# A change to a kernel

A Trainium2 kernel in Tile for eight cores. Each change is traced through the code before it is run; then its result is given, and at the end why.

## The inputs

From the reference program:

~~~python
kernel_name = 'mk_prb_d1_jaxref_r8_367c42'
_drawn_inputs = setup_float32
def setup_float32(seed: int=0):
    np.random.seed(seed)
    _w = jnp.asarray
    def _L0_attn_setup():
        import jax, jax.numpy as jnp
        import numpy as np
        EMBED_DIM = 128
        NUM_HEADS = 16
        D_K = EMBED_DIM // NUM_HEADS
        B, T = (4, 256)
        key = jax.random.key(0)
        k_x, k_wqkv, k_wo = jax.random.split(key, 3)
        x = jax.random.normal(k_x, (B, T, EMBED_DIM), dtype=jnp.float32)
        std = np.sqrt(2.0 / EMBED_DIM).astype(np.float32)
        W_qkv = jax.random.normal(k_wqkv, (EMBED_DIM, 3 * EMBED_DIM), dtype=jnp.float32) * std
        b_qkv = jnp.zeros((3 * EMBED_DIM,), dtype=jnp.float32)
        W_o = jax.random.normal(k_wo, (EMBED_DIM, EMBED_DIM), dtype=jnp.float32) * std
        b_o = jnp.zeros((EMBED_DIM,), dtype=jnp.float32)
        return {'x': x, 'W_qkv': W_qkv, 'b_qkv': b_qkv, 'W_o': W_o, 'b_o': b_o}
    _L0_attn_in = _L0_attn_setup()
    def _L0_ffn_setup():
        import jax, jax.numpy as jnp
        import numpy as np
        B, S, D, F, E, K = (2, 256, 128, 256, 8, 2)
        key = jax.random.key(0)
        ks = jax.random.split(key, 5)
        scale = 0.02
        return {'x': jax.random.normal(ks[0], (B, S, D), dtype=jnp.float32), 'Wg': jax.random.normal(ks[1], (E, D), dtype=jnp.float32) * scale, 'W1': jax.random.normal(ks[2], (E, F, D), dtype=jnp.float32) * scale, 'W2': jax.random.normal(ks[3], (E, F, D), dtype=jnp.float32) * scale, 'W3': jax.random.normal(ks[4], (E, D, F), dtype=jnp.float32) * scale}
    _L0_ffn_in = _L0_ffn_setup()
    _d = {'L0_attn_x': _L0_attn_in['x'], 'L0_attn_W_qkv': _L0_attn_in['W_qkv'], 'L0_attn_b_qkv': _L0_attn_in['b_qkv'], 'L0_attn_W_o': _L0_attn_in['W_o'], 'L0_attn_b_o': _L0_attn_in['b_o'], 'L0_ffn_Wg': _L0_ffn_in['Wg'], 'L0_ffn_W1': _L0_ffn_in['W1'], 'L0_ffn_W2': _L0_ffn_in['W2'], 'L0_ffn_W3': _L0_ffn_in['W3']}
    _x0 = _d['L0_attn_x']
    _d['L0_attn_x'] = jax.random.normal(jax.random.fold_in(jax.random.key(0), 1), (4, 512, 128), dtype=_x0.dtype)
    del _x0
    return _d
def setup_float32(seed=0):
    import zlib
    import numpy as np
    out = dict(_drawn_inputs(seed))
    spreads = {'L0_attn_b_qkv': (0.0, 0.1), 'L0_attn_b_o': (0.0, 0.345)}
    factors = {'L0_ffn_Wg': 8.0, 'L0_ffn_W1': 8.0, 'L0_ffn_W2': 8.0, 'L0_ffn_W3': 8.0}
    for name, (base, spread) in spreads.items():
        noise = np.random.default_rng([zlib.crc32(name.encode()), seed]).standard_normal(out[name].shape)
        drawn = base * np.exp(spread * noise) if base else spread * noise
        out[name] = jnp.asarray(drawn.astype(out[name].dtype))
    for name, factor in factors.items():
        out[name] = (out[name] * factor).astype(out[name].dtype)
    return out
def setup_inputs():
    return {k: jnp.asarray(v).astype(jnp.bfloat16) for k, v in setup_float32(0).items()}
~~~

## The kernel

This version passes the check below. Lines that stand in the diff are not repeated here, as marked.

~~~python
import ml_dtypes
import numpy as np
import concourse.bass as bass
from concourse import mybir
from concourse.kernels.custom_comms.operand import get_peer_info
from concourse.libnrt import ArmIdentity, TRN2_NUM_CORES_PER_NODE
BF = mybir.dt.bfloat16
F32 = mybir.dt.float32
I32 = mybir.dt.int32
ACT = mybir.ActivationFunctionType
ALU = mybir.AluOpType
AX = mybir.AxisListType
ENG = mybir.EngineType
T, D, H, DK, E, F = 512, 128, 16, 8, 8, 256
NEG = -1.0e30
SCALE = float(DK) ** -0.5
SUM_LO, SUM_HI = 1.0e-18, 1.0e18
N_ARMS = 4 * TRN2_NUM_CORES_PER_NODE
def input_shard_spec():
    return {"L0_attn_x": (("core_a", "core_b"), None, None)}
def _rank0_of(arm):
    chip = int(arm) // 8 * 8
    for k in range(chip, chip + 8):
        other = ArmIdentity(k, n=N_ARMS)
        if other.logical % 8 == 0:
            return other.pa
# ... lines 27 to 51 stand in the diff
    x = ins["L0_attn_x"]
    wqkv, bqkv = ins["L0_attn_W_qkv"], ins["L0_attn_b_qkv"]
    wo, bo = ins["L0_attn_W_o"], ins["L0_attn_b_o"]
    wg, w1, w2, w3 = ins["L0_ffn_Wg"], ins["L0_ffn_W1"], ins["L0_ffn_W2"], ins["L0_ffn_W3"]
    out = outs[0]
    cb_np, hmx_np, tri_np = _constants()
    cb_d = nc.inline_tensor(cb_np.astype(ml_dtypes.bfloat16), name="const_cb")
    hmx_d = nc.inline_tensor(hmx_np.astype(ml_dtypes.bfloat16), name="const_hm")
    tri_d = nc.inline_tensor(tri_np.astype(ml_dtypes.bfloat16), name="const_tri")
    with (
        tc.sbuf_pool(name="sb", bufs=1) as sb,
        tc.psum_pool(name="ps", bufs=2) as ps,
        tc.psum_pool(name="ms", bufs=3) as ms,
# ... lines 65 to 82 stand in the diff
        w1_sb = sb.tile([128, E, 2, D], BF, name="w1_sb")
        w3_sb = sb.tile([128, E, F], BF, name="w3_sb")
# ... lines 85 to 107 stand in the diff
        av = ps1.tile([128, 2, H, DK + 1], F32, name="av")
        av0 = nc.tensor.matmul(
            av[:].rearrange("p a h d -> p (a h d)"), lhsT=zero[:, 0:128], rhs=zero[:, 0:288],
            start=True, stop=False, skip_group_check=True,
# ... lines 112 to 180 stand in the diff
                mybir.DependencyInfo(mybir.DependencyClass.NoSync, mybir.DependencyReason.DATA),
                reason="psum group order",
            )
        def accumulate(dst, first, lhsT, rhs):
            m = nc.tensor.matmul(dst, lhsT=lhsT, rhs=rhs, start=False, stop=False, skip_group_check=True)
            after(m, first)
        def attend(a, j):
            for h in range(H):
                accumulate(
                    av[:, a, h, :], av0, P[:, j, h, 2 * a : 2 * a + 2, :].rearrange("p t i -> p (t i)"),
                    vaug[:, j, h, :],
                )
        rs = sb.tile([128, 2, H], F32, name="rs")
        at = sb.tile([128, 2, H, DK], BF, name="at")
        good = sb.tile([128, 2, H], BF, name="good")
        def normalize(a):
            nc.vector.reciprocal(rs[:, a, :], av[:, a, :, DK])
# ... lines 198 to 205 stand in the diff
            atp = ms.tile([128, 2, 128], BF, name="atp", tag="ms")
            for a in range(2):
                nc.tensor.transpose(atp[:, a, :], at[:, a, :, :].rearrange("p h d -> p (h d)"), ident)
            nc.vector.tensor_copy(atT[:], atp[:])
            yo = ms.tile([128, 2, D], F32, name="yo", tag="ms")
            for a in range(2):
                nc.tensor.matmul(yo[:, a, :], lhsT=ones[0:1, :], rhs=bo_sb[:], start=True, stop=False)
                nc.tensor.matmul(yo[:, a, :], lhsT=bv[:], rhs=wo_sb[:], start=False, stop=False)
                nc.tensor.matmul(yo[:, a, :], lhsT=atT[:, a, :], rhs=wo_sb[:], start=False, stop=True)
            nc.vector.tensor_tensor(xr[:], yo[:], xo[:], op=ALU.add)
# ... lines 216 to 278 stand in the diff
            for n in range(2):
                for a in range(2):
                    e = 2 * pair + n
                    nc.tensor.matmul(
# ... lines 283 to 290 stand in the diff
                for s in range(2):
# ... lines 292 to 366 stand in the diff
        with tc.If(count < 2 * H * 128):
            with tc.For_i(0, 8, 1) as hh:
                qs = sb.tile([128, 256], BF, name="qs")
                nc.vector.tensor_copy(
                    qs[:].unsqueeze(1), QE[:, bass.ds(hh, 1), :, :].rearrange("p h t i -> p h (t i)")
                )
                for g in range(2):
                    rows = slice(64 * g, 64 * g + 64)
                    for a in range(2):
                        n = 2 * a + 2
                        sf = ps.tile([128, 2, 256], F32, name="sf", tag="sc")
                        nc.tensor.matmul(
                            sf[:, 0 : a + 1].rearrange("q a k -> q (a k)"),
                            lhsT=qs[rows, 128 * a : 128 * a + 128],
                            rhs=KT[rows, 0 : 256 * (a + 1)], start=True, stop=True,
                        )
                        sm = sb.tile([128, 2, 256], F32, name="sm", tag="sm")
                        if a:
                            nc.vector.tensor_copy(sm[:, 0, :], sf[:, 0, :])
                        nc.vector.tensor_tensor(
                            sm[:, a, :].unsqueeze(1), sf[:, a, :].unsqueeze(1),
                            tri[:, bass.ds(par, 1), :], op=ALU.add,
                        )
                        mx = sb.tile([128, 1], F32, name="mx", tag="mx")
                        nc.vector.tensor_reduce(
                            mx[:], sm[:, 0 : a + 1, :].rearrange("q a k -> q (a k)"), axis=AX.X, op=ALU.max
                        )
                        nc.vector.tensor_scalar(mx[:], mx[:], -SCALE, None, op0=ALU.mult)
                        pf = sb.tile([128, 512], BF, name="pf", tag="pf")
                        nc.scalar.activation(
                            pf[:, 0 : 256 * (a + 1)],
                            sm[:, 0 : a + 1, :].rearrange("q a k -> q (a k)"), ACT.Exp, scale=SCALE, bias=mx[:],
                        )
                        pt = ps.tile([128, 4, 128], BF, name="pt", tag="sc")
                        for j in range(n):
                            nc.tensor.transpose(pt[:, j, :], pf[:, 128 * j : 128 * j + 128], ident)
                        pts = sb.tile([128, 4, 128], BF, name="pts", tag="pts")
                        nc.vector.tensor_copy(pts[:, 0:n, :], pt[:, 0:n, :])
                        avf = ps.tile([128, DK + 1], F32, name="avf", tag="sc")
                        for j in range(n):
                            nc.tensor.matmul(
                                avf[:], lhsT=pts[:, j, :],
                                rhs=vaug[:, j, bass.ds(hh + 8 * g, 1), :].rearrange("p h d -> p (h d)"),
                                start=j == 0, stop=j == n - 1,
                            )
                        rf = sb.tile([128, 1], F32, name="rf", tag="rf")
                        nc.vector.reciprocal(rf[:], avf[:, DK : DK + 1])
                        nc.vector.tensor_scalar(
                            at[:, a, bass.ds(hh + 8 * g, 1), :].rearrange("p h d -> p (h d)"), avf[:, 0:DK], rf[:],
                            None, op0=ALU.mult,
                        )
            project()
        o = sb.tile([128, 2, D], BF, name="o")
        nc.vector.tensor_tensor(o[:], acc[:], xr[:], op=ALU.add)
        with tc.collective(
            replica_groups=[list(range(8))], shared_outs=[recv[:]], sems=1
        ) as cc:
            (arrived,) = cc.sems
            for arm in tc.SwitchCoreId([ENG.Pool], n=N_ARMS):
                rank = arm.logical % 8
                if rank:
                    dst = _rank0_of(arm)
                    peer = get_peer_info(arm.pa, dst)
                    for a in range(2):
                        cc.remote_dma(
                            recv[:, rank // 2, a, rank % 2, :], o[:, a, :], remote_sem=arrived,
                            pid=peer.peer_pid, routing_id=peer.peer_routing_id,
                            dma_engine_mask=peer.peer_dma_mask,
                        )
                else:
                    total = 0
                    for k in range(int(arm) // 8 * 8, int(arm) // 8 * 8 + 8):
                        if k != int(arm):
                            total += 2 * get_peer_info(ArmIdentity(k, n=N_ARMS).pa, arm.pa).peer_dma_mask.bit_count()
                    cc.wait_entry_barrier(synchronizes=[recv[:]])
                    cc.wait_inc(arrived, total, acquire=[recv[:]])
        ov = out.rearrange("b (a q p) d -> q b a p d", a=2, p=2)
        nc.sync.dma_start(out=ov[:, 0, :, 0, :], in_=o[:])
        nc.scalar.dma_start(out=ov[:, 0, :, 1, :], in_=recv[:, 0, :, 1, :])
        nc.sync.dma_start(
            out=ov[:, 1:4].rearrange("q b a p d -> q (b a) (p d)"),
            in_=recv[:, 1:4].rearrange("q b a p d -> q (b a) (p d)"),
        )
~~~

## The check

Each version is built for the chip and then run in the instruction-level simulator with its race detector on. The run must end, and the outputs must be finite and agree with the reference within bounds. A version can fail by a data race, a semaphore race, a deadlock, NaN or inf, wrong values, a read of memory that it has not written, or a refusal by the build. The simulator fills memory that was never written with NaN and refuses most reads of bytes that still belong to an earlier tile. Tile gives a tile its slot at its first write; tiles of one tag take their slots in the order in which the code first writes them, while other ready work may be reordered; a deadlock over slots is found when the kernel is built.

## Change 1, to the kernel above

~~~diff
--- before.py
+++ after.py
@@ -27,25 +27,21 @@
     raise AssertionError("no rank 0 on the chip")
 def _constants():
     ident = np.eye(128, dtype=np.float32)
-    onehot = np.zeros((128, 64), np.float32)
-    onehot[np.arange(128), np.arange(128) % 64] = 1.0
     iota = np.tile(np.arange(8, dtype=np.float32), (128, 1))
     hmx = np.zeros((128, 8, 64), np.float32)
     hmx[np.arange(128), (np.arange(128) // DK) % 8, :] = 1.0
-    i = np.arange(64)[:, None, None]
-    c = np.arange(2)[None, :, None]
-    k = np.arange(64)[None, None, :]
-    masks = []
-    for p in range(2):
-        u = np.where(2 * k + c > 2 * i + p, NEG, 0.0).astype(np.float32).reshape(64, 128)
-        masks.append(np.concatenate([u, u], axis=0))
-    masks = np.stack(masks, axis=1).reshape(128, 256)
-    q = np.arange(128)[:, None, None]
-    kk = np.arange(128).reshape(1, 2, 1, 64)
-    qq, cc = q[:, :, :, None], c[:, None, :, :]
-    tri = [np.where(2 * kk + cc > 2 * qq + p, NEG, 0.0).astype(np.float32).reshape(128, 256) for p in range(2)]
-    tri = np.stack(tri, axis=1)
-    cb = np.concatenate([ident, onehot, masks, iota], axis=1)
+    c = np.arange(2)[:, None, None, None]
+    k = np.arange(64)[None, :, None, None]
+    p = np.arange(2)[None, None, :, None]
+    i = np.arange(64)[None, None, None, :]
+    keep = (2 * k + c <= 2 * i + p).astype(np.float32).reshape(128, 128)
+    q = np.arange(128)[:, None, None, None, None]
+    p = np.arange(2)[None, :, None, None, None]
+    f = np.arange(2)[None, None, :, None, None]
+    c = np.arange(2)[None, None, None, :, None]
+    k = np.arange(64)[None, None, None, None, :]
+    tri = np.where(128 * f + 2 * k + c > 2 * q + p, NEG, 0.0).astype(np.float32).reshape(128, 2, 256)
+    cb = np.concatenate([ident, keep, iota], axis=1)
     return cb, hmx, tri
 def kernel(tc, ins, outs):
     nc = tc.nc
@@ -65,18 +61,19 @@
         tc.psum_pool(name="ps1", bufs=1) as ps1,
         nc.allow_low_precision(reason="bf16 operands"),
     ):
+        order = tc.manual_schedule(engines={ENG.PE, ENG.DVE, ENG.Activation, ENG.Pool})
+        order.__enter__()
         x_sb = sb.tile([128, 2, 2, D], BF, name="x_sb")
         nc.sync.dma_start(out=x_sb[:], in_=x[0].rearrange("(a q c) d -> q a c d", a=2, c=2))
-        cbt = sb.tile([128, 456], BF, name="cbt")
+        cbt = sb.tile([128, 264], BF, name="cbt")
         nc.sync.dma_start(out=cbt[:], in_=cb_d[:, :])
-        ident, onehot = cbt[:, 0:128], cbt[:, 128:192]
-        masks, iota = cbt[:, 192:448].rearrange("q (p k) -> q p k", p=2), cbt[:, 448:456]
+        ident, iota = cbt[:, 0:128], cbt[:, 256:264]
+        keep2 = cbt[:, 128:256].rearrange("k (p i) -> k p i", p=2)
         wqkv_sb = sb.tile([128, 384], BF, name="wqkv_sb")
         nc.scalar.dma_start(out=wqkv_sb[:], in_=wqkv[:, :])
         bqv = sb.tile([128, 2], BF, name="bqv")
         nc.gpsimd.dma_start(out=bqv[:], in_=bqkv.rearrange("(s p) -> p s", s=3)[:, 0::2])
         hmx = sb.tile([128, 8, 64], BF, name="hmx")
-        nc.sync.dma_start(out=hmx[:], in_=hmx_d[:, :, :])
         wg_sb = sb.tile([8, D], BF, name="wg_sb")
         nc.gpsimd.dma_start(out=wg_sb[:], in_=wg[:, :])
         w2_sb = sb.tile([128, E, 2, D], BF, name="w2_sb")
@@ -85,23 +82,36 @@
         bo_sb = sb.tile([1, D], BF, name="bo_sb")
         wo_sb = sb.tile([128, D], BF, name="wo_sb")
         tri = sb.tile([128, 2, 256], BF, name="tri")
-        nc.sync.dma_start(out=w2_sb[:], in_=w2.rearrange("e (p s) d -> p e s d", s=2))
-        nc.sync.dma_start(out=w1_sb[:], in_=w1.rearrange("e (p s) d -> p e s d", s=2))
+        w2v = w2.rearrange("e (p s) d -> p e s d", s=2)
+        w1v = w1.rearrange("e (p s) d -> p e s d", s=2)
+        nc.sync.dma_start(out=w2_sb[:, 0:4], in_=w2v[:, 0:4])
+        nc.sync.dma_start(out=hmx[:], in_=hmx_d[:, :, :])
+        nc.sync.dma_start(out=w2_sb[:, 4:8], in_=w2v[:, 4:8])
+        nc.sync.dma_start(out=w1_sb[:], in_=w1v)
         nc.sync.dma_start(out=w3_sb[:], in_=w3.rearrange("e d f -> d e f"))
         nc.sync.dma_start(out=wo_sb[:], in_=wo[:, :])
         nc.sync.dma_start(out=bo_sb[:], in_=bo[:].rearrange("(o d) -> o d", o=1))
         nc.sync.dma_start(out=tri[:], in_=tri_d[:, :, :])
-        pid = nc.vector.partition_id()
-        par = nc.vector.snap(pid % 2, min_val=0, max_val=1)
+        nc.scalar.preload_act_table_set("natural_log_exp_and_others")
         zero = sb.tile([128, 512], BF, name="zero")
         nc.vector.memset(zero[:], 0.0)
         eps = sb.tile([128, 1], F32, name="eps")
         nc.vector.memset(eps[:], 1e-5)
         ones = sb.tile([128, 128], BF, name="ones")
         nc.vector.memset(ones[:], 1.0)
+        pid = nc.vector.partition_id()
+        par = nc.vector.snap(pid % 2, min_val=0, max_val=1)
         P = sb.tile([128, 4, H, 4, 64], BF, name="P")
         vaug = sb.tile([128, 4, H, DK + 1], BF, name="vaug")
         recv = sb.tile([128, 4, 2, 2, D], BF, name="recv")
+        bq = sb.tile([128, 1], F32, name="bq")
+        bv = sb.tile([128, 128], BF, name="bv")
+        nc.gpsimd.memset(vaug[:, :, :, DK : DK + 1], 1.0)
+        nc.gpsimd.memset(P[:, 1, :, 0, :], 0.0)
+        nc.gpsimd.tensor_copy(bq[:], bqv[:, 0:1])
+        nc.gpsimd.memset(P[:, 3, :, 2, :], 0.0)
+        nc.gpsimd.tensor_copy(bv[:], bqv[:, 1:2].to_broadcast([128, 128]))
+        nc.gpsimd.memset(recv[:], 0.0)
         warm = ps.tile([128, 2, 512], F32, name="warm", tag="sc")
         for n in range(8):
             nc.tensor.matmul(warm[:, n % 2, :], lhsT=zero[:, 0:128], rhs=zero[:], start=True, stop=True)
@@ -112,69 +122,75 @@
         )
         st = sb.tile([128, 4, 6], F32, name="st")
         mv = sb.tile([128, 2, 2, 2], F32, name="mv")
+        lnv = sb.tile([128, 2, 2], F32, name="lnv")
         rstd = sb.tile([128, 2, 2], F32, name="rstd")
         xn = sb.tile([128, 2, 2, D], BF, name="xn")
-        blocks = [(a, c) for a in range(2) for c in range(2)]
-        for a, c in blocks:
-            nc.vector.bn_stats(st[:, 2 * a + c, :], x_sb[:, a, c, :])
-        for a, c in blocks:
-            nc.vector.bn_aggr(mv[:, a, c, :], st[:, 2 * a + c, :])
-        nc.scalar.activation(rstd[:], mv[:, :, :, 1], ACT.Sqrt, bias=eps[:])
-        nc.vector.reciprocal(rstd[:], rstd[:])
-        for a, c in blocks:
-            eng = nc.gpsimd if (a, c) == (1, 1) else nc.vector
-            eng.tensor_scalar(
+        for a in range(2):
+            for c in range(2):
+                nc.vector.bn_stats(st[:, 2 * a + c, :], x_sb[:, a, c, :])
+            for c in range(2):
+                nc.vector.bn_aggr(mv[:, a, c, :], st[:, 2 * a + c, :])
+            nc.scalar.activation(lnv[:, a, :], mv[:, a, :, 1], ACT.Ln, bias=eps[:])
+            nc.scalar.activation(rstd[:, a, :], lnv[:, a, :], ACT.Exp, scale=-0.5)
+        def apply_norm(a, c):
+            nc.vector.tensor_scalar(
                 xn[:, a, c, :], x_sb[:, a, c, :], mv[:, a, c, 0:1], rstd[:, a, c : c + 1],
                 op0=ALU.subtract, op1=ALU.mult,
             )
-        nc.gpsimd.memset(vaug[:, :, :, DK : DK + 1], 1.0)
-        nc.gpsimd.memset(P[:, 1, :, 0, :], 0.0)
-        nc.gpsimd.memset(P[:, 3, :, 2, :], 0.0)
-        nc.gpsimd.memset(recv[:], 0.0)
-        xo = sb.tile([128, 2, D], BF, name="xo")
-        nc.vector.tensor_copy(xo[:].unsqueeze(2), x_sb[:, :, bass.ds(par, 1), :])
-        um = sb.tile([128, 128], BF, name="um")
-        nc.vector.tensor_copy(um[:].unsqueeze(1), masks[:, bass.ds(par, 1), :])
-        tp = ms.tile([128, 2, 2, 128], BF, name="tp", tag="ms")
-        for a, c in blocks:
-            nc.tensor.transpose(tp[:, a, c, :], xn[:, a, c, :], ident)
         xT = sb.tile([128, 4, 128], BF, name="xT")
         xoT = sb.tile([128, 2, 128], BF, name="xoT")
-        nc.vector.tensor_copy(xoT[:].unsqueeze(2), tp[:, :, bass.ds(par, 1), :])
-        nc.scalar.copy(
-            xT[:].rearrange("p (a f) (c i) -> p a f c i", a=2, c=2),
-            tp[:].rearrange("p a c (f i) -> p a f c i", f=2),
-        )
-        kq = ps.tile([128, 1024], F32, name="kq", tag="sc")
-        nc.tensor.matmul(kq[:, 512:768], lhsT=wqkv_sb[:, 0:128], rhs=xoT[:], start=True, stop=True)
-        nc.tensor.matmul(kq[:, 0:512], lhsT=wqkv_sb[:, 128:256], rhs=xT[:], start=True, stop=True)
-        bq = sb.tile([128, 1], F32, name="bq")
-        nc.gpsimd.tensor_copy(bq[:], bqv[:, 0:1])
+        tps = [ms.tile([128, 2, 128], BF, name=f"tp{a}", tag="ms") for a in range(2)]
+        def flip_x(a):
+            for c in range(2):
+                nc.tensor.transpose(tps[a][:, c, :], xn[:, a, c, :], ident)
+        def keep_x(a, copy):
+            copy(
+                xT[:, 2 * a : 2 * a + 2, :].rearrange("p f (c i) -> p f c i", c=2),
+                tps[a][:].rearrange("p c (f i) -> p f c i", f=2),
+            )
+        def own_x(a):
+            nc.vector.tensor_copy(
+                xoT[:, a, :].rearrange("p (f i) -> p f i", f=2), xT[:, 2 * a : 2 * a + 2, bass.ds(par * 64, 64)]
+            )
+        kq = ps.tile([128, 2, 512], F32, name="kq", tag="sc")
+        KT = sb.tile([128, 512], BF, name="KT")
         qT = sb.tile([128, 256], BF, name="qT")
-        nc.scalar.activation(qT[:], kq[:, 512:768], ACT.Identity, bias=bq[:])
-        KT = sb.tile([128, 512], BF, name="KT")
-        nc.vector.tensor_copy(KT[:, 0:256], kq[:, 0:256])
         QE = sb.tile([128, 8, 4, 64], BF, name="QE")
+        def mm_k(a):
+            nc.tensor.matmul(
+                kq[:, 0, 256 * a : 256 * a + 256], lhsT=wqkv_sb[:, 128:256], rhs=xT[:, 2 * a : 2 * a + 2, :],
+                start=True, stop=True,
+            )
+        def mm_q(a):
+            nc.tensor.matmul(
+                kq[:, 1, 128 * a : 128 * a + 128], lhsT=wqkv_sb[:, 0:128], rhs=xoT[:, a, :], start=True, stop=True
+            )
+        def keep_k(a):
+            nc.scalar.copy(KT[:, 256 * a : 256 * a + 256], kq[:, 0, 256 * a : 256 * a + 256])
+        def keep_q(a):
+            nc.vector.tensor_scalar(
+                qT[:, 128 * a : 128 * a + 128], kq[:, 1, 128 * a : 128 * a + 128], bq[:], None, op0=ALU.add
+            )
         def expand_q(t):
             nc.vector.tensor_tensor(
                 QE[:, :, t, :], qT[:, 64 * t : 64 * t + 64].unsqueeze(1).to_broadcast([128, 8, 64]), hmx[:],
                 op=ALU.mult,
             )
-        expand_q(0)
-        nc.scalar.copy(KT[:, 256:512], kq[:, 256:512])
+        xo = sb.tile([128, 2, D], BF, name="xo")
+        keep = sb.tile([128, 64], BF, name="keep")
+        own = sb.tile([128, 2, 2], F32, name="own")
         def scores(j, t):
             s = ps.tile([128, 2, 8, 64], F32, name="s", tag="sc")
             for g in range(2):
                 rows = slice(64 * g, 64 * g + 64)
-                if j == t:
-                    nc.tensor.matmul(
-                        s[:, g, :, :], lhsT=um[rows, :], rhs=onehot[rows, :].unsqueeze(1).to_broadcast([64, 8, 64]),
-                        start=True, stop=False,
-                    )
                 nc.tensor.matmul(
-                    s[:, g, :, :], lhsT=KT[rows, 128 * j : 128 * j + 128], rhs=QE[rows, :, t, :], start=j != t, stop=True
+                    s[:, g, :, :], lhsT=KT[rows, 128 * j : 128 * j + 128], rhs=QE[rows, :, t, :], start=True, stop=True
                 )
             nc.scalar.activation(P[:, j, :, t, :], s[:].rearrange("p g h i -> p (g h) i"), ACT.Exp, scale=SCALE)
+            if j == t:
+                nc.gpsimd.tensor_tensor(
+                    P[:, j, :, t, :], P[:, j, :, t, :], keep[:].unsqueeze(1).to_broadcast([128, H, 64]), op=ALU.mult
+                )
         def after(ins, first):
             tc.add_manual_dep(
                 ins.ins, first.ins.name,
@@ -198,8 +214,6 @@
             nc.vector.tensor_tensor(
                 at[:, a], av[:, a, :, 0:DK], rs[:, a, :].unsqueeze(2).to_broadcast([128, H, DK]), op=ALU.mult
             )
-        bv = sb.tile([128, 128], BF, name="bv")
-        nc.gpsimd.tensor_copy(bv[:], bqv[:, 1:2].to_broadcast([128, 128]))
         atT = sb.tile([128, 2, 128], BF, name="atT")
         xr = sb.tile([128, 2, D], F32, name="xr")
         def project():
@@ -216,63 +230,66 @@
         w1T = sb.tile([128, E, 2, 128], BF, name="w1T")
         w2T = sb.tile([128, E, 2, 128], BF, name="w2T")
         w3T = sb.tile([128, E, 2, D], BF, name="w3T")
-        def flip(dst, src, half, strided=False):
+        def flip(src, half, strided=False):
             wp = ms.tile([128, 4, 2, 128], BF, name="wp", tag="ms")
             for e in range(4):
                 for s in range(2):
                     blk = src[:, 4 * half + e, s::2] if strided else src[:, 4 * half + e, s, :]
                     nc.tensor.transpose(wp[:, e, s, :], blk, ident)
+            return wp
+        def keep_w(dst, half, wp):
             nc.vector.tensor_copy(dst[:, 4 * half : 4 * half + 4, :, :], wp[:])
         rT = sb.tile([128, 2, 128], BF, name="rT")
         wgT = sb.tile([128, 8], BF, name="wgT")
         gate = sb.tile([128, 2, 8], BF, name="gate")
-        def gating():
+        gsb = sb.tile([128, 3, 8], F32, name="gsb")
+        sc = sb.tile([128, 2, 8], F32, name="sc")
+        m8 = sb.tile([128, 2, 8], F32, name="m8")
+        i8 = sb.tile([128, 2, 8], mybir.dt.uint32, name="i8")
+        i8f = sb.tile([128, 2, 2], F32, name="i8f")
+        dm = sb.tile([128, 2], F32, name="dm")
+        e2 = sb.tile([128, 2], F32, name="e2")
+        pr = sb.tile([128, 2, 2], F32, name="pr")
+        pick = sb.tile([128, 2, 2, 8], F32, name="pick")
+        def gating_transposes():
             rp = ms.tile([128, 3, 128], BF, name="rp", tag="ms")
             for a in range(2):
                 nc.tensor.transpose(rp[:, a, :], xo[:, a, :], ident)
             nc.tensor.transpose(rp[:, 2, 0:8], wg_sb[:], ident[0:8, 0:8])
             nc.vector.tensor_copy(rT[:], rp[:, 0:2, :])
             nc.vector.tensor_copy(wgT[:], rp[:, 2, 0:8])
-            gps = ms.tile([128, 24], F32, name="gps", tag="ms")
+        def gating_scores():
+            gps = ms.tile([128, 3, 8], F32, name="gps", tag="ms")
             for a in range(2):
-                nc.tensor.matmul(gps[:, 8 * a : 8 * a + 8], lhsT=rT[:, a, :], rhs=wgT[:], start=True, stop=True)
-            nc.tensor.matmul(gps[:, 16:24], lhsT=ones[:], rhs=wgT[:], start=True, stop=True)
-            gsb = sb.tile([128, 24], F32, name="gsb")
+                nc.tensor.matmul(gps[:, a, :], lhsT=rT[:, a, :], rhs=wgT[:], start=True, stop=True)
+            nc.tensor.matmul(gps[:, 2, :], lhsT=ones[:], rhs=wgT[:], start=True, stop=True)
+            return gps
+        def gating_top(gps):
             nc.vector.tensor_copy(gsb[:], gps[:])
-            nmean = sb.tile([128, 2], F32, name="nmean")
-            nc.vector.tensor_scalar(nmean[:].unsqueeze(2), mv[:, :, bass.ds(par, 1), 0], -1.0, None, op0=ALU.mult)
-            rso = sb.tile([128, 2], F32, name="rso")
-            nc.vector.tensor_copy(rso[:].unsqueeze(2), rstd[:, :, bass.ds(par, 1)])
-            sc = sb.tile([128, 2, 8], F32, name="sc")
-            m8 = sb.tile([128, 2, 8], F32, name="m8")
-            i8 = sb.tile([128, 2, 8], mybir.dt.uint32, name="i8")
-            i8f = sb.tile([128, 2, 8], F32, name="i8f")
+            nc.vector.tensor_tensor(
+                sc[:], gsb[:, 2, :].unsqueeze(1).to_broadcast([128, 2, 8]),
+                own[:, :, 0].unsqueeze(2).to_broadcast([128, 2, 8]), op=ALU.mult,
+            )
+            nc.vector.tensor_tensor(sc[:], gsb[:, 0:2, :], sc[:], op=ALU.subtract)
             for a in range(2):
-                nc.vector.scalar_tensor_tensor(
-                    sc[:, a, :], gsb[:, 16:24], nmean[:, a : a + 1], gsb[:, 8 * a : 8 * a + 8],
-                    op0=ALU.mult, op1=ALU.add,
-                )
                 nc.vector.max(m8[:, a, :], sc[:, a, :])
+            nc.vector.tensor_tensor(dm[:], m8[:, :, 1], m8[:, :, 0], op=ALU.subtract)
+            nc.vector.tensor_tensor(dm[:], dm[:], own[:, :, 1], op=ALU.mult)
+            for a in range(2):
                 nc.vector.max_index(i8[:, a, :], m8[:, a, :], sc[:, a, :])
-            nc.gpsimd.tensor_copy(i8f[:, :, 0:2], i8[:, :, 0:2])
-            dm = sb.tile([128, 2], F32, name="dm")
-            nc.gpsimd.tensor_tensor(dm[:], m8[:, :, 1], m8[:, :, 0], op=ALU.subtract)
-            nc.gpsimd.tensor_tensor(dm[:], dm[:], rso[:], op=ALU.mult)
-            e2 = sb.tile([128, 2], F32, name="e2")
+            nc.vector.tensor_copy(i8f[:], i8[:, :, 0:2])
+        def gating_exp():
             nc.scalar.activation(e2[:], dm[:], ACT.Exp)
-            pr = sb.tile([128, 2, 2], F32, name="pr")
+        def gating_weights():
             nc.vector.tensor_scalar(pr[:, :, 0], e2[:], 1.0, None, op0=ALU.add)
             nc.vector.reciprocal(pr[:, :, 0], pr[:, :, 0])
             nc.vector.tensor_tensor(pr[:, :, 1], pr[:, :, 0], e2[:], op=ALU.mult)
-            gtmp = sb.tile([128, 2, 8], F32, name="gtmp")
-            for a in range(2):
-                nc.gpsimd.tensor_scalar(
-                    gtmp[:, a, :], iota, i8f[:, a, 1:2], pr[:, a, 1:2], op0=ALU.is_equal, op1=ALU.mult
-                )
-                nc.gpsimd.tensor_scalar(
-                    sc[:, a, :], iota, i8f[:, a, 0:1], pr[:, a, 0:1], op0=ALU.is_equal, op1=ALU.mult
-                )
-            nc.gpsimd.tensor_tensor(gate[:], gtmp[:], sc[:], op=ALU.add)
+            nc.vector.tensor_tensor(
+                pick[:], iota.unsqueeze(1).unsqueeze(1).to_broadcast([128, 2, 2, 8]),
+                i8f[:].unsqueeze(3).to_broadcast([128, 2, 2, 8]), op=ALU.is_equal,
+            )
+            nc.vector.tensor_tensor(pick[:], pick[:], pr[:].unsqueeze(3).to_broadcast([128, 2, 2, 8]), op=ALU.mult)
+            nc.vector.tensor_tensor(gate[:], pick[:, :, 0, :], pick[:, :, 1, :], op=ALU.add)
         h2g = sb.tile([128, E, 2, 256], BF, name="h2g")
         def second(pair):
             gb = ms.tile([128, 2, 2, 128], F32, name="gb", tag="ms")
@@ -283,8 +300,6 @@
                         gb[:, n, a, :], lhsT=gate[:, a, e : e + 1].to_broadcast([128, 128]), rhs=ident,
                         start=True, stop=True,
                     )
-            gbs = sb.tile([128, 2, 256], BF, name="gbs", bufs=2)
-            nc.vector.tensor_copy(gbs[:], gb[:].rearrange("p n a q -> p n (a q)"))
             for n in range(2):
                 e = 2 * pair + n
                 h2 = ms.tile([128, 2, 256], F32, name="h2", tag="ms")
@@ -292,75 +307,130 @@
                     nc.tensor.matmul(h2[:, s, :], lhsT=w2T[:, e, s, :], rhs=xoT[:], start=True, stop=True)
                 nc.vector.tensor_tensor(
                     h2g[:, e, :, :], h2[:],
-                    gbs[:, n, :].unsqueeze(1).to_broadcast([128, 2, 256]),
+                    gb[:, n].rearrange("p a q -> p (a q)").unsqueeze(1).to_broadcast([128, 2, 256]),
                     op=ALU.mult,
                 )
+        apply_norm(0, 0)
+        apply_norm(0, 1)
+        flip_x(0)
+        keep_x(0, nc.scalar.copy)
+        nc.vector.tensor_copy(keep[:].unsqueeze(1), keep2[:, bass.ds(par, 1), :])
+        apply_norm(1, 0)
+        apply_norm(1, 1)
+        flip_x(1)
+        own_x(0)
+        mm_k(0)
+        mm_q(0)
+        keep_k(0)
+        keep_x(1, nc.vector.tensor_copy)
+        keep_q(0)
+        expand_q(0)
+        vps = ms.tile([128, 4, H, DK], F32, name="vps", tag="ms")
+        def mm_v(j):
+            nc.tensor.matmul(vps[:, j, :, :], lhsT=xT[:, j, :], rhs=wqkv_sb[:, 256:384], start=True, stop=True)
+        mm_v(0)
+        mm_v(1)
+        mm_k(1)
+        keep_k(1)
+        mm_v(2)
+        mm_v(3)
         scores(0, 0)
         expand_q(1)
+        own_x(1)
+        mm_q(1)
+        keep_q(1)
+        scores(1, 1)
+        w2a = flip(w2_sb, 0)
+        nc.vector.tensor_copy(vaug[:, :, :, 0:DK], vps[:])
         scores(0, 1)
-        scores(1, 1)
-        vps = ms.tile([128, 4, H, DK], F32, name="vps", tag="ms")
-        for j in range(4):
-            nc.tensor.matmul(vps[:, j, :, :], lhsT=xT[:, j, :], rhs=wqkv_sb[:, 256:384], start=True, stop=True)
-        nc.vector.tensor_copy(vaug[:, :, :, 0:DK], vps[:])
         expand_q(2)
+        nc.vector.tensor_copy(xo[:].unsqueeze(2), x_sb[:, :, bass.ds(par, 1), :])
+        nc.vector.tensor_copy(own[:, :, 0].unsqueeze(2), mv[:, :, bass.ds(par, 1), 0])
+        nc.vector.tensor_copy(own[:, :, 1].unsqueeze(2), rstd[:, :, bass.ds(par, 1)])
+        gating_transposes()
         expand_q(3)
-        gating()
+        keep_w(w2T, 0, w2a)
+        gps = gating_scores()
+        gating_top(gps)
+        w2b = flip(w2_sb, 1)
+        scores(2, 2)
+        gating_exp()
+        keep_w(w2T, 1, w2b)
+        gating_weights()
+        w1a = flip(w1_sb, 0)
+        scores(3, 3)
+        keep_w(w1T, 0, w1a)
+        attend(0, 0)
+        w1b = flip(w1_sb, 1)
         scores(0, 2)
-        attend(0, 0)
+        keep_w(w1T, 1, w1b)
         attend(0, 1)
-        flip(w2T, w2_sb, 0)
         scores(0, 3)
         normalize(0)
+        second(0)
+        scores(1, 2)
         attend(1, 0)
-        flip(w2T, w2_sb, 1)
-        scores(1, 2)
-        second(0)
         scores(1, 3)
+        second(1)
+        scores(2, 3)
         attend(1, 1)
-        second(1)
-        scores(2, 2)
-        flip(w1T, w1_sb, 0)
-        scores(2, 3)
+        attend(1, 3)
+        w3a = flip(w3_sb, 0, strided=True)
+        keep_w(w3T, 0, w3a)
+        nc.scalar.preload_act_table_set("silu_and_others")
         attend(1, 2)
-        flip(w1T, w1_sb, 1)
-        scores(3, 3)
-        attend(1, 3)
         normalize(1)
         nc.vector.tensor_scalar(good[:], av[:, :, :, DK], SUM_LO, None, op0=ALU.is_ge)
         nc.vector.scalar_tensor_tensor(good[:], av[:, :, :, DK], SUM_HI, good[:], op0=ALU.is_le, op1=ALU.mult)
+        cnt = sb.tile([1, 1], I32, name="cnt")
+        cntf = sb.tile([1, 1], F32, name="cntf")
+        def first(a, quad):
+            h1 = ps.tile([128, 4, 2, 128], F32, name="h1", tag="sc")
+            for n in range(4):
+                for s in range(2):
+                    nc.tensor.matmul(
+                        h1[:, n, s, :], lhsT=w1T[:, 4 * quad + n, s, :], rhs=xoT[:, a, :], start=True, stop=True
+                    )
+            sl = sb.tile([128, 4, 2, 128], BF, name="sl", bufs=4)
+            nc.scalar.activation(sl[:], h1[:], ACT.Silu)
+            return sl
+        def hidden(a, quad, sl):
+            hid = sb.tile([128, 4, 2, 128], BF, name="hid", bufs=4)
+            nc.vector.tensor_tensor(
+                hid[:], sl[:], h2g[:, 4 * quad : 4 * quad + 4, :, 128 * a : 128 * a + 128], op=ALU.mult
+            )
+            return hid
+        def third(a, quad, hid):
+            for n in range(4):
+                for s in range(2):
+                    accumulate(acc[:, a, :], acc0, hid[:, n, s, :], w3T[:, 4 * quad + n, s, :])
+        sl00 = first(0, 0)
+        second(2)
+        sl01 = first(0, 1)
         cps = ms.tile([1, 32], F32, name="cps", tag="ms")
         nc.tensor.matmul(cps[:], lhsT=ones[:, 0:1], rhs=good[:].rearrange("p a h -> p (a h)"), start=True, stop=True)
-        cnt = sb.tile([1, 1], I32, name="cnt")
-        cntf = sb.tile([1, 1], F32, name="cntf")
         nc.vector.tensor_reduce(cntf[:], cps[:], axis=AX.X, op=ALU.add)
         nc.vector.tensor_copy(cnt[:], cntf[:])
         project()
-        flip(w3T, w3_sb, 0, strided=True)
-        second(2)
-        flip(w3T, w3_sb, 1, strided=True)
         second(3)
+        w3b = flip(w3_sb, 1, strided=True)
+        keep_w(w3T, 1, w3b)
         acc = ms.tile([128, 2, D], F32, name="acc", tag="ms")
         acc0 = nc.tensor.matmul(
             acc[:].rearrange("p a d -> p (a d)"), lhsT=zero[:, 0:128], rhs=zero[:, 0:256],
             start=True, stop=False, skip_group_check=True,
         )
-        for a in range(2):
-            cols = slice(128 * a, 128 * a + 128)
-            for quad in range(2):
-                h1 = ps.tile([128, 4, 2, 128], F32, name="h1", tag="sc")
-                for n in range(4):
-                    for s in range(2):
-                        nc.tensor.matmul(
-                            h1[:, n, s, :], lhsT=w1T[:, 4 * quad + n, s, :], rhs=xoT[:, a, :], start=True, stop=True
-                        )
-                sl = sb.tile([128, 4, 2, 128], BF, name="sl", bufs=2)
-                hid = sb.tile([128, 4, 2, 128], BF, name="hid", bufs=2)
-                nc.scalar.activation(sl[:], h1[:], ACT.Silu)
-                nc.vector.tensor_tensor(hid[:], sl[:], h2g[:, 4 * quad : 4 * quad + 4, :, cols], op=ALU.mult)
-                for n in range(4):
-                    for s in range(2):
-                        accumulate(acc[:, a, :], acc0, hid[:, n, s, :], w3T[:, 4 * quad + n, s, :])
+        h00 = hidden(0, 0, sl00)
+        sl10 = first(1, 0)
+        third(0, 0, h00)
+        h01 = hidden(0, 1, sl01)
+        sl11 = first(1, 1)
+        third(0, 1, h01)
+        h10 = hidden(1, 0, sl10)
+        third(1, 0, h10)
+        h11 = hidden(1, 1, sl11)
+        third(1, 1, h11)
+        order.__exit__(None, None, None)
         count = nc.values_load(
             cnt[0:1, 0:1], min_val=0, max_val=4096,
         )
~~~

### Trace

1. The hunks in order.
 - `_constants`: `onehot` and `masks` go; `keep` (128×128) arrives; `tri` is rebuilt; `cb` becomes 264 wide.
 - Setup: `tc.manual_schedule` over PE, DVE, Activation and Pool; `cbt` [128,264]; `hmx` loads later; `w2_sb` loads in halves; a table preload; the Pool memsets and the `bq`, `bv` copies move up.
 - Norm to scores: `rstd` by Ln and Exp; `tps` is two `ms` tiles; `kq` is [128,2,512] under `sc`; `xoT` is taken from `xT`; the diagonal mask becomes a Pool multiply on `P`.
 - `bv` leaves its old place.
 - `flip` is split from `keep_w`; gating is split and moves to DVE; `gps` and `gsb` are [128,3,8].
 - `second`: `gbs` and its copy are removed.
 - `second`'s multiply reads `gb`; the main sequence is reordered; `sl` and `hid` have 4 buffers.

2. Constants. Widths 128+128+8 = 264 match `cbt`, and `iota` at 256:264 matches. `keep` rows are 64c+k and columns 64p+i. `xT` is filled by `"p f (c i) -> p f c i"`, so column 64c+i of block j=2a+f is token 128j+2i+c. The query column i of block t is token 128t+2i+p. For j=t the condition 2k+c <= 2i+p is the causal one. `tri` has axes (q,p,f,c,k), giving column index 128f+64c+k for token 128f+2k+c, the order of `KT`. Both are right.

3. Does the multiplied mask risk inf times zero? The exponent now sees unmasked diagonal scores. The normalized x has unit variance and the weights have std 0.125, so q and k entries have std near 1.4. The scaled dot product over 8 has std near 2, far below fp32's exp overflow. The Pool multiply uses only SBUF operands (`P`, `keep`), and follows the Exp by Tile's dependency. Later `attend` reads follow the multiply.

4. Norm and own queries. `lnv` is ln(var+1e-5), and Exp with scale -0.5 gives the inverse root. The Trainium skill's page on ScalarE lists exp and ln together in `natural_log_exp_and_others`, so the named first set covers both. `own_x` slices `bass.ds(par * 64, 64)`: par=0 takes columns 0..63, par=1 takes 64..127, both within 128. Its output column 64f+i is row q of block a. `par` is snapped on DVE before its use.

5. First-read coverage. `expand_q(0)` reads `qT` 0:64 after `keep_q(0)` wrote 0:128; `expand_q(2)` reads 128:192 after `keep_q(1)`. `scores(1,1)` reads `KT` 128:256 from `keep_k(0)`; `scores(2,2)` reads 256:384 from `keep_k(1)`. `attend(0,1)` needs P[1,t=0] from the memset and P[1,t=1] from `scores(1,1)`. `attend(1,3)` needs P[3,t=2] from the memset and P[3,t=3] from `scores(3,3)`. `attend(1,2)` needs (2,2) and (2,3), both earlier. All have writers.

6. Can fixed engine order deadlock on `sc`, two slots of two banks? `warm` has no reader. `kq` lives until `keep_q(1)`. `scores(0,0)` takes the other slot, and its Exp releases it without `kq`. `mm_q(1)` and `keep_q(1)` precede `scores(1,1)` in code, so that tile can get a slot. Later score tiles are released by ACT in the same order. `first(0,0)` and `first(0,1)` fill slots that Silu releases before `first(1,0)`. No cycle.

7. The same for `ms`, three one-bank slots. `tps0`, `tps1` and `vps` fill them. `w2a` follows `keep_x(0)` on ACT. `rp` needs `tps1`, released by `keep_x(1)` on DVE. `gps` needs `vps`, released by the `vaug` copy, which stands before the gating copies. A middle trip: `w1b` follows `keep_w(w2T, 1, w2b)` and `keep_w(w1T, 0, w1a)`. `second` holds `gb` and two `h2`, exactly three, and its multiplies depend on nothing issued later. At the end `cps`, `atp`, `yo`, the last `second`, `w3b` and `acc` pass in order. `acc` then stays, leaving two slots, enough for `atp` and `yo` if the fallback runs `project()`. PSUM is 4+3+1 = 8 banks. No deadlock.

8. PSUM accumulation. `mm_k(0)` and `mm_k(1)` are one-matmul groups in bank 0 of `kq`; the second clears written-bits but leaves the data. The four `mm_v` writes behave likewise. `av` and `acc` start with `av0` and `acc0`, and later matmuls use `start=False`, kept behind them by `after`. Tile's tracker orders different engines on a bank. Closed.

9. Gating. `sc` is the raw score minus mean times the column sum, the earlier arithmetic. `dm` is scaled by `own[:, :, 1]`, the rstd. `pick` is [128,2,2,8]: `iota` is broadcast against the two indices, then scaled by `pr`, and the two picks are added. `pr[:, :, 0]` is 1/(1+e2), `pr[:, :, 1]` is e2 times that. These operands are in SBUF with at most three free dimensions.

10. `second` after the change. `gb = ms.tile([128, 2, 2, 128], F32, ..., tag="ms")` and `h2 = ms.tile([128, 2, 256], F32, ..., tag="ms")` both come from `tc.psum_pool(name="ms", bufs=3)`. The multiply is `nc.vector.tensor_tensor(h2g[:, e, :, :], h2[:], gb[:, n].rearrange("p a q -> p (a q)")...)`. Is one input in SBUF? `h2[:]` is a PSUM matmul output. The second is `gb[:, n]`, also a PSUM matmul output. The removed pair `gbs = sb.tile(...)` and `nc.vector.tensor_copy(gbs[:], gb[:]...)` had put the second in SBUF.

11. The Trainium skill's page on PSUM states that a VectorE instruction may take at most one tensor input from PSUM, and that with two the second reads as zeros with no error. The broadcast `gb` is a tensor input, not a pointer scalar, so the exception does not cover it. For pair 0, n=0 the product is h2 times 0; pairs 1, 2 and 3 repeat it. So all eight experts of `h2g` are zero on such a machine.

12. Consequence. `hidden` multiplies Silu output by `h2g`, giving zero. `third` adds zero to `acc`, which `acc0` set to zero. Then `o = acc + xr` holds attention and residual without the expert term. The weights W1, W2 and W3 have std 0.16 over widths 128 (W1, W2) and 256 (W3), so that term is of order one or more. The result is finite and far from a reference that includes the experts.

13. Other multiplies checked for the same shape. `normalize` pairs `av` with SBUF `rs`; `good` pairs `av` with SBUF `good`; `xr` pairs `yo` with SBUF `xo`; the final add pairs `acc` with SBUF `xr`; `hidden` reads two SBUF tiles. Only `second` has two PSUM tensors.

14. Weighing. Order, slots, coverage and masks close. The fault in `second` is met on every schedule and every core, in eight instructions. The rule says no error is reported, so wrong values rank above a build refusal, though a refusal of the operands is possible. A simulator that reads both PSUM inputs would let it pass. The forecast is finite output missing the expert term.

Verdict before the run: it gives wrong values (chance of passing: 33 in 100).

### Result

The version was refused by the build.

~~~text
AssertionError: tensor_tensor: in0 and in1 cannot both be in PSUM; an instruction reads at most one non-scalar input from PSUM (copy one to SBUF first)
~~~

## Trying a fix

Steps 10 and 11 found it: the message's `in0` is `h2[:]` and its `in1` the broadcast `gb[:, n]` in `second`, both PSUM tiles. The build refuses what step 11 expected to read zeros. One input must come from SBUF; one `gbs` copy per pair serves both multiplies.

~~~diff
--- before.py
+++ after.py
@@ -301,4 +301,6 @@
                         start=True, stop=True,
                     )
+            gbs = sb.tile([128, 2, 256], BF, name="gbs", bufs=2)
+            nc.vector.tensor_copy(gbs[:], gb[:].rearrange("p n a q -> p n (a q)"))
             for n in range(2):
                 e = 2 * pair + n
@@ -308,5 +310,5 @@
                 nc.vector.tensor_tensor(
                     h2g[:, e, :, :], h2[:],
-                    gb[:, n].rearrange("p a q -> p (a q)").unsqueeze(1).to_broadcast([128, 2, 256]),
+                    gbs[:, n, :].unsqueeze(1).to_broadcast([128, 2, 256]),
                     op=ALU.mult,
                 )
~~~

Each multiply now reads `h2` from PSUM and `gbs` from SBUF, as the passing kernel did. The copy stands on DVE before both multiplies and frees `gb` earlier, so three `ms` slots still suffice. The two buffers add 2 KiB per partition of SBUF. The other printed multiplies have at most one PSUM tensor. The remaining risk is a second fault that the refusal hid, in the fixed order, the table preloads or the fallback; a pass is more likely. Chance of passing: 80 in 100.

The patched version passed the check.

The run confirms that one SBUF input satisfies the build and that the rest of the change passes the check; the patched version was not run on a chip. The patch cures the fault for the check. It gives up the removal of `gbs`: four DVE copies return. The values do not change by it: `gate` is already bf16 and the matmul with `ident` only spreads it, so a bf16 `gbs` loses nothing. Copying `h2` instead would also serve, with two copies per pair.

## Why change 1 failed

The deciding rule is that a VectorE instruction may take at most one tensor input from PSUM. The Trainium skill's PSUM page states it as a limit of the engine, and the build enforces it on the operands of `tensor_tensor`. Before the change, `nc.vector.tensor_copy(gbs[:], gb[:].rearrange("p n a q -> p n (a q)"))` protected the multiply by bringing the gate into SBUF.

On a chip. The build refuses this version, so no program exists and nothing reaches a chip.

The trace in hindsight. The forecast expected a failure but named the wrong kind. Steps 10 and 11 found the exact fault. Step 12 then followed step 11's statement that the second input reads as zeros with no error, which describes silicon, and assumed that a program would be built. Step 14 ranked wrong values "above a build refusal" on that basis. Both tiles come from a PSUM pool, which is known when the kernel is built, so the build can see the fault, and its refusal comes before any run. Step 12's zeroed expert term was never reached.

Step 13 holds: with that one multiply mended, the patched version passed.

To carry over. When a change removes an evacuation copy, check the pool of every tensor input of the VectorE operations that read the copy; two inputs from PSUM are refused at build, so the silicon's silent behaviour does not decide the result.
